# A change to a kernel

A Trainium2 kernel in raw Bass. Each change is traced through the code before it is run; then its result is given, and at the end why.

## The inputs

The reference program's inputs, by name, type and shape:

~~~text
x: float32 [16, 128, 128]
cond_1024: float32 [16, 128]
L0_cond_Wx: float32 [128, 512]
L0_cond_Wh: float32 [128, 512]
L0_cond_b: float32 [512]
L0_attn_Wq: float32 [128, 16, 64]
L0_attn_Wkv_down: float32 [128, 32]
L0_attn_Wk_up: float32 [32, 16, 64]
L0_attn_Wv_up: float32 [32, 16, 64]
L0_attn_Wout: float32 [16, 64, 128]
L0_cond2_Wz: float32 [256, 128]
L0_cond2_bz: float32 [128]
L0_cond2_Wr: float32 [256, 128]
L0_cond2_br: float32 [128]
L0_cond2_Wh: float32 [256, 128]
L0_cond2_bh: float32 [128]
L0_cond2_Wp: float32 [128, 128]
L0_cond2_bp: float32 [128]
L0_ffn_gate_w: float32 [8, 128]
L0_ffn_w1: float32 [8, 128, 512]
L0_ffn_b1: float32 [8, 512]
L0_ffn_w2: float32 [8, 512, 128]
L0_ffn_b2: float32 [8, 128]
~~~

## The kernel

This version passes the check below. Parts that the changes do not touch are left out, as marked.

~~~python
import numpy as np
import concourse.bass as bass
from concourse import mybir
from contextlib import ExitStack
B, T, D = 16, 128, 128
H, HD, LD = 16, 64, 32
E, F = 8, 512
GS = 8
TOK = GS * B
NG = T // GS
TB = 16
NBLK = T // TB
HQ = 4
HG = H // HQ
NU = B // 2
FC = F // 128
NEG = -1.0e30
SH = 256.0
SW = 256.0
SP = SH * SW
W1_STEP = (17, 18, 19, 20, 21, 22, 23, 25)
LAG = 30
LAST = T + LAG
O_S, O_T, O_V = 2, 4, 5
O_P = (10, 13)
NVIS = NBLK + 1
# ... lines 27 to 35 stand in the diff
def half_at(k):
    for h, o in enumerate(O_P):
        q, r = divmod(k - o, TB)
        if r == 0 and 1 <= q <= NBLK:
            return 2 * (q - 1) + h
    return None
def latents_at(k):
    return k // GS - 1 if k % GS == 0 and GS <= k <= T else None
def visit_of(i):
    return (i + 1) // 2, 0 if i == 0 else (i - 1) % 2
def tiles_of(m):
# ... lines 47 to 53 stand in the diff
    groups = {}
    for m in range(NVIS):
# ... lines 56 to 59 left out
        elif m == NVIS - 2:
            for e in range(E):
                groups.setdefault((up_step(m, e) + 3, "A"), []).extend((m, e, tg) for tg in range(n))
        else:
            for at, slot, (e, tg) in DOWNS:
                if tg < n:
# ... lines 66 to 71 stand in the diff
        UP_AT.setdefault(up_step(_m, _e), []).append((_m, _e))
DOWN_AT = down_groups()
ORDER = {}
for _at in sorted(DOWN_AT):
    for _d in DOWN_AT[_at]:
# ... lines 77 to 82 stand in the diff
    f32 = mybir.dt.float32
    f16 = mybir.dt.float16
# ... lines 85 to 87 left out
    AX = mybir.AxisListType
    ctx = ExitStack()
    with ctx:
        def sb(name, shape, dt=f32):
            return ctx.enter_context(nc.sbuf_tensor(name, shape, dt))
        def pb(name, shape, dt=f32):
            return ctx.enter_context(nc.psum_tensor(name, shape, dt))
        def sem(name):
            return ctx.enter_context(nc.semaphore(name))
        ident = sb("ident", [128, 128])
# ... lines 98 to 103 left out
        bias = sb("bias", [128, 2, 128])
# ... lines 105 to 127 left out
        gateW = sb("gateW", [128, E])
        tri = sb("tri", [128, E, E])
# ... lines 130 to 134 left out
        x1T = sb("x1T", [128, T * B])
# ... lines 136 to 138 left out
        g8 = sb("g8", [128, T + 2, B])
        gp = g8[:, T, :]
# ... lines 141 to 150 left out
        gB = sb("gB", [128, B])
        gC = sb("gC", [128, B])
# ... lines 153 to 164 stand in the diff
        hid = sb("hid", [128, NHID, FC, 2 * TOK])
        early = hid[0:HD, :, :, :].rearrange("p s c t -> p (s c t)")
        WqT = early[:, 0:2048].rearrange("p (h d) -> p h d", h=H)
# ... lines 168 to 185 stand in the diff
        pG = pb("pG", [128, 4, GS, B])
        pS = pb("pS", [128, 512])
        pV = pb("pV", [128, 512])
        pC = pb("pC", [128, 512])
        pH = [pb(f"pH{n}", [128, 512]) for n in range(2)]
# ... lines 191 to 203 left out
        cleared = sem("cleared")
# ... lines 205 to 241 left out
        g_prop = sem("g_prop")
        g_p = sem("g_p")
        lat_mm = sem("lat_mm")
        lat_done = sem("lat_done")
        lat_split = sem("lat_split")
        latn_done = sem("latn_done")
# ... lines 248 to 251 left out
        s_mm = sem("s_mm")
        mx_done = sem("mx_done")
# ... lines 254 to 259 stand in the diff
        ot_done = sem("ot_done")
        proj_mm = sem("proj_mm")
        x1_done = sem("x1_done")
        r_mm = sem("r_mm")
        r_copy = sem("r_copy")
        r_low = sem("r_low")
        r_th = sem("r_th")
# ... lines 267 to 273 stand in the diff
        acc_done = sem("acc_done")
        stored = [sem(f"stored{n}") for n in range(6)]
        block = ctx.enter_context(nc.Block())
        def whole(t):
# ... lines 278 to 284 stand in the diff
        V_ = pV[:, 0:256].rearrange("p (j c) -> p j c", j=4)
        def seq(t, p, h):
            return t[:, :].rearrange("p (t b) -> p t b", b=B)[:, TB * p:TB * (p + 1), 8 * h:8 * h + 8].rearrange("p t b -> p b t")
        def bank_of(slot):
# ... lines 289 to 292 left out
        def _(sp):
# ... lines 294 to 317 left out
            for m in range(NVIS - 3, NVIS):
                for tg in range(2):
                    used = slots_used(m, tg) + (tg < len(tiles_of(m)))
                    if used:
                        sp.wait_ge(stored[2 * (m % 3) + tg], 16 * used)
        @block.gpsimd
        def _(pool):
            pool.memset(whole(bias), 0.0).then_inc(cleared, 1)
            pool.memset(whole(gscale), 0.0).then_inc(cleared, 1)
            pool.memset(whole(ind32), 0.0).then_inc(cleared, 1)
            pool.memset(whole(b2), 0.0).then_inc(cleared, 1)
            pool.memset(whole(lT), 0.0).then_inc(cleared, 1)
            pool.wait_ge(loaded_i, 3 * 16)
# ... lines 331 to 340 stand in the diff
                pool.memset(onesP[q:q + 1, :], 1.0).then_inc(set_ones, 1)
            pool.wait_ge(set_ones, 4)
            def split_latents(G):
                c = slice(GS * G, GS * G + GS)
                pool.wait_ge(lat_done, G + 1)
                pool.tensor_copy(lathi[:, :, c], latT[:, :, c]).then_inc(lat_split, 1)
                pool.wait_ge(lat_split, 2 * G + 1)
                pool.tensor_tensor(latlo[:, :, c], latT[:, :, c], lathi[:, :, c], ALU.subtract).then_inc(lat_split, 1)
                pool.wait_ge(lat_split, 2 * G + 2)
            def spread_queries(n):
# ... lines 351 to 353 left out
                if n == 0:
                    pool.wait_ge(cleared, NCLEAR)
                if n >= 2:
                    pool.wait_ge(s_mm, n - 1)
                for q in range(HQ):
                    r = slice(32 * q, 32 * q + 32)
                    pool.tensor_copy(qbd[r, n % 2, :, :, q, :],
# ... lines 361 to 371 stand in the diff
                    split_latents(latents_at(k))
                n = unit_at(k, O_S)
                if unit_at(k + 1, O_S) is not None and (n is None or n + 1 != unit_at(k + 1, O_S)):
# ... lines 375 to 382 stand in the diff
                return nc.tensor.matmul(o, lhsT=lhsT, rhs=rhs, start=start, stop=stop, skip_group_check=True)
            def flat(t):
                return t.rearrange("p a b -> p (a b)")
# ... lines 386 to 403 stand in the diff
                mm(pL[:, :, :, :].rearrange("p g s b -> p (g s b)"), biasP[:, 0, :], ind[:, :], start=True)
                if G == 0:
                    pe.wait_ge(set_lwx, 2)
                    pe.wait_ge(loaded_x0, 16)
                if G == 1:
                    pe.wait_ge(loaded_x, 16)
                for g in range(4):
                    mm(pL[:, g, :, :].rearrange("p s b -> p (s b)"), lWx[:, g, :], xT[:, G * TOK:(G + 1) * TOK])
            def l_step(t):
# ... lines 413 to 420 left out
                for g in range(4):
                    last = mm(pL[:, g, s, :], lWhi[:, g, :], hlo[:, t, :])
                last.then_inc(l_gates, 1)
            def lat_q(G, k):
                hi, lo = (flat(t[:, GS * G + 1:GS * G + GS + 1, :]) for t in (hhi, hlo))
                pe.wait_ge(l_lo, GS * G + GS)
                if G == 0:
# ... lines 428 to 438 stand in the diff
                mm(M, Wkvdlo[:, :], hi).then_inc(lat_mm, 1)
                before_c(k)
                for g in range(HG):
                    Y, heads = pC[:, TOK * g:TOK * (g + 1)], slice(128 * g, 128 * (g + 1))
                    mm(Y, Wqkhi[:, heads], hi, start=True)
                    mm(Y, Wqkhi[:, heads], lo)
                    last = mm(Y, Wqklo[:, heads], hi)
                last.then_inc(q_mm, 1)
            def scores(n):
                p, u = divmod(n, NU)
                L = keys(p)
# ... lines 450 to 453 left out
                if n:
                    pe.wait_ge(exp_done, 4 * n)
                mm(S_of(L)[:, :, L - TB:L], ident16[:, :], cmask[:, :, :], start=True)
                for j in range(4):
                    b = 2 * u + j // 2
                    S = S_of(L)[:, j, :]
                    mm(S, flat(qbd[:, n % 2, 0, j, :, :]), lathi[:, b, 0:L])
                    mm(S, flat(qbd[:, n % 2, 0, j, :, :]), latlo[:, b, 0:L])
                    last = mm(S, flat(qbd[:, n % 2, 1, j, :, :]), lathi[:, b, 0:L])
# ... lines 463 to 487 stand in the diff
                if hh == 0:
                    pe.wait_ge(set_vo, 1)
                before_c(k)
                for g in range(HG):
                    o = OT[:, hh % 2, :, :, :].rearrange("p u (b g) (c t) -> p u b g c t", g=2, c=2)[:, :, :, g // 2, g % 2, :]
                    last = mm(pC[:, 0:TOK], Wvo[:, g, :], o.rearrange("p u b t -> p (u b) t"), start=(g == 0))
                last.then_inc(proj_mm, 1)
            def g_fill(G):
                if G == 0:
                    pe.wait_ge(set_gru, 8)
                else:
                    pe.wait_ge(g_c, GS * G)
                pe.wait_ge(x1_done, 2 * (G // 2) + 2)
                mm(pG[:, :, :, :].rearrange("p g s b -> p (g s b)"), biasP[:, 1, :], ind[:, :], start=True)
                for g in range(3):
                    mm(pG[:, g, :, :].rearrange("p s b -> p (s b)"), gWx[:, g, :], x1T[:, G * TOK:(G + 1) * TOK])
            def g_step(t):
# ... lines 505 to 509 left out
                else:
# ... lines 511 to 515 left out
                    for g in range(2):
                        last = mm(pG[:, g, s, :], gWhi[:, g, :], glo[:, t - 1, :])
                last.then_inc(g_rz, 1)
            def g_candidate(t):
                pe.wait_ge(g_rh, t + 1)
                W = gW1 if t % 4 == 0 else gW2
                mm(pG[:, 2, t % GS, :], W[:, 2, :], gRZ[:, 0, :]).then_inc(g_cand, 1)
            def g_propagate(t):
                pe.wait_ge(g_h, t + 1)
# ... lines 525 to 538 stand in the diff
                W = len(tiles) * TOK
                pe.wait_ge(g_lo, GS * (tiles[-1] + 1))
                if n >= 2:
                    pe.wait_ge(gelu, 2 * (n - 1))
                hi, lo = (flat(t[:, GS * tiles[0]:GS * (tiles[-1] + 1), :]) for t in (ghi, glo))
                for c in range(2):
                    Y, cols = pH[cp][:, 256 * c:256 * c + W], slice(128 * (2 * cp + c), 128 * (2 * cp + c + 1))
                    mm(Y, w1hi[:, e, cols], hi, start=(c == 0))
                    mm(Y, w1hi[:, e, cols], lo)
                    last = mm(Y, w1lo[:, e, cols], hi)
                last.then_inc(up_mm, 1)
            def experts_down(k, slot):
                for at, (m, e, tg) in enumerate(DOWN_AT[(k, slot)]):
                    n = ORDER[(m, e, tg)]
                    pe.wait_ge(gelu, 4 * (E * m + e + 1))
# ... lines 554 to 556 left out
                    if at == 0:
                        before = [ORDER[d] for (j, sl), ds in DOWN_AT.items() if sl == slot and j < k for d in ds]
                        if before:
                            pe.wait_ge(acc_done, max(before) + 1)
# ... lines 561 to 568 stand in the diff
                        last = mm(Y, hid[:, e % NHID, c, TOK * tg:TOK * (tg + 1)], w2[:, e, c, :])
                    last.then_inc(down_mm, 1)
# ... lines 571 to 577 left out
            for k in range(STEPS):
                t, g = k, k - LAG
# ... lines 580 to 585 stand in the diff
                    keep_warm(k, 3)
                if half_at(k) is not None and k % TB == O_P[1]:
                    project(half_at(k), k)
                if latents_at(k) is not None and k % TB == 0:
                    lat_q(latents_at(k), k)
                if (k, "A") in DOWN_AT:
                    experts_down(k, "A")
                if 0 <= g < T:
# ... lines 594 to 614 stand in the diff
                    lat_q(latents_at(k), k)
                if half_at(k) is not None and k % TB != O_P[1]:
# ... lines 617 to 622 stand in the diff
                    pe.wait_ge(loaded_fold, 4 * 16)
                    for h in range(H):
                        last = mm(pH[0][:, LD * h:LD * (h + 1)], WqT[:, h, :], WkT[:, h, :], start=True)
                    last.then_inc(fold_qk, 1)
                if k == 2:
                    for h in range(H):
# ... lines 629 to 636 stand in the diff
                    scores(unit_at(k, O_S))
                if k < LAG:
                    keep_warm(k, 0 if k in (1, 2) else 2)
        @block.scalar
        def _(act):
            A = nc.scalar.activation
            act.dma_start(whole(h0T), a["h0T"]).then_inc(loaded_h, 16)
            act.dma_start(xT[:, 0:TOK], a["xT"][:, 0:TOK]).then_inc(loaded_x0, 16)
# ... lines 645 to 700 left out
            def q_copy(G):
                par, t0 = (G // 2) % 2, GS * (G % 2)
                act.wait_ge(q_mm, G + 1)
                if G >= 4:
                    act.wait_ge(qbd_done, HQ * NU * (G // 2 - 1))
                A(qh[:, par, 0, :, :, t0:t0 + GS], pC[:, :].rearrange("p (g s b) -> p b g s", g=HG, b=B),
                  ACT.Copy, scale=1.0 / SP).then_inc(q_hi, 1)
            def exps(n):
                L = keys(n // NU)
# ... lines 710 to 724 stand in the diff
                if n == 0:
                    act.wait_ge(loaded_moe, 4 * 16)
                if cp == 0 and E * m + e >= NHID:
                    act.wait_ge(down_mm, max(ORDER[(m - 1, e, tg)] for tg in range(len(tiles_of(m - 1)))) + 1)
                W = TOK * len(tiles_of(m))
                for c in range(2):
                    A(hid[:, e % NHID, 2 * cp + c, 0:W], pH[cp][:, 256 * c:256 * c + W], ACT.Gelu,
                      bias=b1[:, e, 2 * cp + c:2 * cp + c + 1], scale=1.0 / SP).then_inc(gelu, 1)
            for k in range(STEPS):
                t, g = k, k - LAG
                if 0 <= g < T:
                    act.wait_ge(g_rz, g + 1)
# ... lines 737 to 776 stand in the diff
            dve.wait_ge(set_bias, 2)
            V.tensor_copy(whole(biasP), whole(bias)).then_inc(set_bias, 1)
            dve.wait_ge(set_bias, 3)
            V.tensor_tensor(bias[64:128, :, :], bias[64:128, :, :], biasP[64:128, :, :], ALU.subtract).then_inc(set_bias, 1)
            dve.wait_ge(set_bias, 4)
            V.tensor_copy(biasP[64:128, :, :], bias[64:128, :, :]).then_inc(set_bias, 1)
            dve.wait_ge(set_bias, 5)
            V.tensor_tensor(bias[96:128, :, :], bias[96:128, :, :], biasP[96:128, :, :], ALU.subtract).then_inc(set_lo, 1)
# ... lines 785 to 787 left out
            for g, half in zip(GATE, HALVES):
                last = V.scalar_tensor_tensor(lWlo[:, g, :], lWh[:, g, :], half * SW, lWhi[:, g, :], ALU.mult, ALU.subtract)
            last.then_inc(set_lo, 1)
            V.scalar_tensor_tensor(hlo[:, 0, :], h0T[:, :], SH, hhi[:, 0, :], ALU.mult, ALU.subtract).then_inc(set_lo, 1)
            def setup(k):
# ... lines 793 to 810 left out
                if k - 1 in W1_STEP:
                    e = W1_STEP.index(k - 1)
                    dve.wait_ge(set_w1hi, e + 1)
                    V.scalar_tensor_tensor(w1lo[:, e, :], w1[:, e, :], SW, w1hi[:, e, :], ALU.mult, ALU.subtract).then_inc(set_w1, 1)
                if k == 4:
                    V.tensor_copy(cmask[:, :, :], mask32[:, :].unsqueeze(1).to_broadcast([128, 4, TB])).then_inc(set_mask, 1)
            def lat_copy(G):
                dve.wait_ge(lat_mm, G + 1)
                if G == 0:
# ... lines 820 to 847 stand in the diff
            def turn_values(n):
                hh, u = divmod(n, 4)
                dve.wait_ge(on_done, n + 1)
                if hh >= 2:
                    dve.wait_ge(proj_mm, hh - 1)
                V.transpose(OT[:, hh % 2, u, :, :], On[:, :, :]).then_inc(ot_done, 1)
            def add_x(hh):
                p, h = divmod(hh, 2)
                dve.wait_ge(proj_mm, hh + 1)
                if hh == 0:
                    dve.wait_ge(loaded_x, 16)
                    dve.wait_ge(loaded_x0, 16)
                V.tensor_tensor(seq(x1T, p, h), pC[:, 0:TOK].rearrange("p (b t) -> p b t", b=8), seq(xT, p, h),
# ... lines 861 to 916 stand in the diff
                    at = T if g % 4 == 0 else g - 1
                    prev, last = g8[:, at, :], T + 1
                    dve.wait_ge(g_tanh, g + 1)
                    V.scalar_tensor_tensor(gRZ[:, :, :], gT[:, :, :], 1.0, g8[:, at:last + 1:last - at, :],
                                           ALU.add, ALU.mult).then_inc(g_rh, 1)
                    V.scalar_tensor_tensor(gA[:, :], gT[:, 1, :], -1.0, prev, ALU.add, ALU.mult).then_inc(g_a, 1)
                if unit_at(k - 1, O_S) is not None:
                    maximum(unit_at(k - 1, O_S))
                if half_at(k) is not None and k % TB == O_P[1]:
                    add_x(half_at(k))
                if 0 <= g < T:
                    dve.wait_ge(g_c, g + 1)
                    V.tensor_tensor(gB[:, :], gRZ[:, 1, :], gC[:, :], ALU.mult).then_inc(g_b, 1)
                    dve.wait_ge(g_b, g + 1)
                    keep = -SH / 2 if g % 4 == 0 else -0.5
                    V.scalar_tensor_tensor(ghi[:, g, :], gA[:, :], keep, gB[:, :], ALU.mult, ALU.add).then_inc(g_hi, 1)
# ... lines 933 to 952 stand in the diff
                    V.tensor_tensor(hfull[:, :], oK[:, :], lC[:, :], ALU.mult).then_inc(l_h, 1)
# ... lines 954 to 975 stand in the diff
    import concourse.bacc as _bacc
    from concourse.bass_utils import run_bass_kernel_spmd as _run
    x = {k: np.asarray(v) for k, v in inputs.items()}
# ... lines 979 to 1020 left out
~~~

## The check

Each version is built for the chip and then run in the instruction-level simulator with its race detector on. The run must end, and the outputs must be finite and agree with the reference within bounds. A version can fail by a data race, a semaphore race, a deadlock, NaN or inf, wrong values, a read of memory that it has not written, or a refusal by the build. The simulator fills memory that was never written with NaN and refuses most reads of bytes that still belong to an earlier tile.

## Change 1, to the kernel above

~~~diff
--- before.py
+++ after.py
@@ -27,9 +27,9 @@
 WARM_END = 42
 NHID = 8
 UPS = tuple(42 + e for e in range(E))
-DOWNS = ((46, "A", (0, 0)), (47, "A", (0, 1)), (49, "A", (1, 0)), (50, "A", (1, 1)), (50, "B", (2, 0)), (50, "B", (2, 1)),
-         (51, "A", (3, 0)), (51, "B", (3, 1)), (51, "B", (4, 0)), (52, "A", (4, 1)), (52, "B", (5, 0)), (53, "B", (5, 1)),
-         (54, "B", (6, 0)), (57, "B", (6, 1)), (59, "B", (7, 0)), (60, "B", (7, 1)))
+DOWNS = ((46, "A", (0, 0)), (47, "A", (1, 0)), (48, "B", (2, 0)), (49, "A", (3, 0)), (50, "A", (4, 0)), (50, "B", (0, 1)),
+         (51, "A", (1, 1)), (51, "B", (2, 1)), (52, "A", (3, 1)), (52, "B", (4, 1)), (53, "B", (5, 0)), (54, "B", (5, 1)),
+         (55, "B", (6, 0)), (57, "B", (6, 1)), (59, "B", (7, 0)), (60, "B", (7, 1)))
 def unit_at(k, o):
     q, u = divmod(k - o, TB)
     return NU * (q - 1) + u if u < NU and 1 <= q <= NBLK else None
@@ -47,7 +47,10 @@
     return [i for i in (2 * m - 1, 2 * m) if 0 <= i < NG]
 def route_step(i):
     m, tg = visit_of(i)
-    return LAST if i == NG - 1 else TB * m + (38 if i == 2 * m else 30)
+    return LAST if i == NG - 1 else TB * m + (30 if i < 2 * m else 44 if 0 < i < NG - 2 else 38)
+def route_stages(i):
+    at = route_step(i)
+    return (at, at + 1, at + 2, at + 2, at + 2) if i >= NG - 2 else (at + 1, at + 2, at + 3, at + 4, at + 5)
 def up_step(m, e):
     return LAST + e if m == NVIS - 1 else 150 + e if m == NVIS - 2 else TB * m + UPS[e]
 def down_groups():
@@ -66,6 +69,7 @@
                     groups.setdefault((TB * m + at, slot), []).append((m, e, tg))
     return groups
 ROUTES = {route_step(i): i for i in range(NG)}
+FIRST, THS, SOFT, PICK, GATES = ({route_stages(i)[n]: i for i in range(NG)} for n in range(5))
 UP_AT = {}
 for _m in range(NVIS):
     for _e in range(E):
@@ -77,6 +81,9 @@
         ORDER[_d] = len(ORDER)
 STEP_OF = {ORDER[_d]: _at for (_at, _slot), _ds in DOWN_AT.items() for _d in _ds}
 STEPS = LAST + 3 + E
+def turned_at(k):
+    n = unit_at(k, O_T)
+    return (n, "C" if n % NU == NU - 1 else "H") if n is not None else None
 def slots_used(m, tg):
     return len([n for n in range(m) if n % 3 == m % 3 and tg < len(tiles_of(n))])
 def build(nc, a, out):
@@ -153,12 +160,14 @@
         latT = sb("latT", [128, B, T])
         lathi = sb("lathi", [128, B, T], f16)
         latlo = sb("latlo", [128, B, T], f16)
-        latN = sb("latN", [128, B, LD + 1])
+        latNhi = sb("latNhi", [128, B, LD + 1], f16)
+        latNlo = sb("latNlo", [128, B, LD + 1], f16)
         qh = sb("qh", [128, 2, 2, B, HG, TB], f16)
         qbd = sb("qbd", [128, 2, 2, 4, HQ, 32], f16)
         mx = sb("mx", [128, 4])
-        P = sb("P", [128, 3, 4, 128])
-        PTs = sb("PTs", [128, 2, 4, 128])
+        P = sb("P", [128, 2, 4, 128])
+        PThi = sb("PThi", [128, 2, 4, 128], f16)
+        PTlo = sb("PTlo", [128, 2, 4, 128], f16)
         rs = sb("rs", [128, 4])
         On = sb("On", [128, 4, LD])
         OT = sb("OT", [128, 2, 4, 4, 32])
@@ -168,18 +177,18 @@
         Wout = early[:, 2048:4096].rearrange("p (h d) -> p h d", h=H)
         WkT = early[:, 4096:4608].rearrange("p (h c) -> p h c", h=H)
         WvT = early[:, 4608:5120].rearrange("p (h c) -> p h c", h=H)
-        lg = sb("lg", [128, E])
-        lmax = sb("lmax", [128, 1])
-        low = sb("low", [128, E])
-        th = sb("th", [128, E])
+        lg = sb("lg", [128, 2, E])
+        lmax = sb("lmax", [128, 2, 1])
+        low = sb("low", [128, 2, E])
+        th = sb("th", [128, 2, E])
         spare = sb("spare", [128, 2])
-        eq = sb("eq", [128, E, E])
-        gt = sb("gt", [128, E, E])
-        rank = sb("rank", [128, E])
-        den = sb("den", [128, E])
-        ex = sb("ex", [128, E])
-        picked = sb("picked", [128, E])
-        sums = sb("sums", [128, 4])
+        eq = sb("eq", [128, 2, E, E])
+        gt = sb("gt", [128, 2, E, E])
+        rank = sb("rank", [128, 2, E])
+        den = sb("den", [128, 2, E])
+        ex = sb("ex", [128, 2, E])
+        picked = sb("picked", [128, 2, E])
+        sums = sb("sums", [128, 2, 4])
         gates = sb("gates", [128, 2, 2, E])
         acc = sb("acc", [128, 3, 2, D])
         pL = pb("pL", [128, 4, GS, B])
@@ -254,6 +263,7 @@
         exp_done = sem("exp_done")
         pt_mm = sem("pt_mm")
         pt_done = sem("pt_done")
+        pt_split = sem("pt_split")
         o_mm = sem("o_mm")
         rs_done = sem("rs_done")
         on_done = sem("on_done")
@@ -267,7 +277,7 @@
         r_cmp = sem("r_cmp")
         r_rank = sem("r_rank")
         r_ranked = sem("r_ranked")
-        route = sem("route")
+        route = [sem(f"route{n}") for n in range(2)]
         up_mm = sem("up_mm")
         gelu = sem("gelu")
         down_mm = sem("down_mm")
@@ -278,7 +288,7 @@
             return t[tuple(slice(None) for _ in t.shape)]
         GATE = (slice(0, 3), slice(3, 4))
         HALVES = (0.5, 1.0)
-        NCLEAR = 10
+        NCLEAR = 12
         PARTS = (0, 64, 96)
         def S_of(L):
             return pS[:, :].rearrange("p (j t) -> p j t", j=4)[:, :, 0:L]
@@ -331,10 +341,12 @@
             pool.tensor_copy(whole(ind), whole(ind32)).then_inc(set_ind, 1)
             pool.memset(whole(P), 0.0).then_inc(cleared, 1)
             pool.memset(whole(qbd), 0.0).then_inc(cleared, 1)
-            pool.memset(whole(latT), 0.0).then_inc(cleared, 1)
-            pool.memset(latN[:, :, LD:LD + 1], 1.0).then_inc(cleared, 1)
+            pool.memset(whole(lathi), 0.0).then_inc(cleared, 1)
+            pool.memset(whole(latlo), 0.0).then_inc(cleared, 1)
+            pool.memset(latNhi[:, :, LD:LD + 1], 1.0).then_inc(cleared, 1)
+            pool.memset(latNlo[:, :, LD:LD + 1], 0.0).then_inc(cleared, 1)
             pool.memset(g8[:, T + 1, :], SH / 2).then_inc(cleared, 1)
-            assert NCLEAR == 10
+            assert NCLEAR == 12
             pool.memset(whole(onesP), 0.0).then_inc(set_ones, 1)
             pool.wait_ge(set_ones, 1)
             for q in PARTS:
@@ -361,11 +373,12 @@
                                      qh[r, p % 2, :, 2 * u:2 * u + 2, :, :].rearrange("p l b (g c) t -> p l (b g) (c t)", g=2)).then_inc(qbd_done, 1)
                 pool.wait_ge(qbd_done, HQ * (n + 1))
             def rank_experts(n):
+                e, g = eq[:, n % 2, :, :], gt[:, n % 2, :, :]
                 pool.wait_ge(r_cmp, 2 * n + 1)
-                pool.tensor_tensor(eq[:, :, :], eq[:, :, :], tri[:, :, :], ALU.mult).then_inc(r_rank, 1)
+                pool.tensor_tensor(e, e, tri[:, :, :], ALU.mult).then_inc(r_rank, 1)
                 pool.wait_ge(r_cmp, 2 * n + 2)
                 pool.wait_ge(r_rank, 2 * n + 1)
-                pool.tensor_tensor(gt[:, :, :], gt[:, :, :], eq[:, :, :], ALU.add).then_inc(r_rank, 1)
+                pool.tensor_tensor(g, g, e, ALU.add).then_inc(r_rank, 1)
                 pool.wait_ge(r_rank, 2 * n + 2)
             for k in range(STEPS):
                 if latents_at(k) is not None:
@@ -375,8 +388,8 @@
                     spread_queries(unit_at(k + 1, O_S))
                 if unit_at(k + 2, O_S) is not None and unit_at(k + 1, O_S) is not None:
                     spread_queries(unit_at(k + 2, O_S))
-                if k in ROUTES:
-                    rank_experts(ROUTES[k])
+                if k in FIRST:
+                    rank_experts(FIRST[k])
         @block.tensor
         def _(pe):
             def mm(o, lhsT, rhs, start=False, stop=True):
@@ -386,18 +399,16 @@
             def keep_warm(k, n):
                 for _ in range(n):
                     mm((pY if k < 5 else pH[0])[:, :], still[:, 0:128], still[:, :], start=True)
-            def bank_c(nq, npj, nr):
+            def before_c(k):
+                nq = len([j for j in range(k) if latents_at(j) is not None])
+                npj = len([j for j in range(k) if half_at(j) is not None])
+                turned = [turned_at(j)[0] for j in range(k) if turned_at(j) is not None and turned_at(j)[1] == "C"]
                 if nq:
                     pe.wait_ge(q_lo, 4 * nq)
                 if npj:
                     pe.wait_ge(x1_done, npj)
-                if nr:
-                    pe.wait_ge(r_copy, 2 * nr)
-            def before_c(k):
-                nq = len([j for j in range(k) if latents_at(j) is not None])
-                npj = len([j for j in range(k) if half_at(j) is not None])
-                nr = len([j for j in range(k) if j in ROUTES])
-                bank_c(nq, npj, nr)
+                if turned:
+                    pe.wait_ge(pt_split, turned[-1] + 1)
             def l_fill(G):
                 if G:
                     pe.wait_ge(l_tanh, GS * G)
@@ -428,11 +439,8 @@
                     pe.wait_ge(set_kvd, 2)
                     pe.wait_ge(set_qk, 1)
                     pe.wait_ge(set_qklo, 1)
-                before = [ORDER[d] for (j, slot), ds in DOWN_AT.items() if slot == "B" and j < k for d in ds]
                 if G:
                     pe.wait_ge(lat_done, G)
-                if before:
-                    pe.wait_ge(acc_done, max(before) + 1)
                 M = pY[:, 3 * TOK:4 * TOK]
                 mm(M, Wkvdhi[:, :], hi, start=True)
                 mm(M, Wkvdhi[:, :], lo)
@@ -463,25 +471,33 @@
                 last.then_inc(s_mm, 1)
             def turn_probs(n, k):
                 pe.wait_ge(exp_done, 4 * (n + 1))
-                if n:
-                    pe.wait_ge(pt_done, n)
-                ups = len([at for at in UP_AT if at < k])
-                if ups:
-                    pe.wait_ge(gelu, 4 * ups)
+                if turned_at(k)[1] == "C":
+                    before_c(k)
+                    bank = pC
+                else:
+                    if n:
+                        pe.wait_ge(pt_split, n)
+                    ups = len([at for at in UP_AT if at < k])
+                    if ups:
+                        pe.wait_ge(gelu, 4 * ups)
+                    bank = pH[1]
                 for j in range(4):
-                    last = nc.tensor.transpose(pH[1][:, 128 * j:128 * (j + 1)], P[:, n % 3, j, :], ident[:, :])
+                    last = nc.tensor.transpose(bank[:, 128 * j:128 * (j + 1)], P[:, n % 2, j, :], ident[:, :])
                 last.then_inc(pt_mm, 1)
             def values(n, k):
                 p, u = divmod(n, NU)
-                pe.wait_ge(pt_done, n + 1)
-                pe.wait_ge(latn_done, p + 1)
+                pe.wait_ge(pt_split, n + 1)
+                pe.wait_ge(latn_done, 2 * (p + 1))
                 if n:
                     pe.wait_ge(on_done, n)
                 before = [ORDER[d] for (j, slot), ds in DOWN_AT.items() if slot == "A" and j < k for d in ds]
                 if before:
                     pe.wait_ge(acc_done, max(before) + 1)
                 for j in range(4):
-                    last = mm(V_[:, j, 0:LD + 1], PTs[:, n % 2, j, :], latN[:, 2 * u + j // 2, :], start=(j == 0))
+                    b = 2 * u + j // 2
+                    mm(V_[:, j, 0:LD + 1], PThi[:, n % 2, j, :], latNhi[:, b, :], start=(j == 0))
+                    mm(V_[:, j, 0:LD + 1], PThi[:, n % 2, j, :], latNlo[:, b, :])
+                    last = mm(V_[:, j, 0:LD + 1], PTlo[:, n % 2, j, :], latNhi[:, b, :])
                 last.then_inc(o_mm, 1)
             def project(hh, k):
                 pe.wait_ge(ot_done, 4 * (hh + 1))
@@ -525,14 +541,15 @@
                 mm(pG[:, 3, (t + 1) % GS, :], gWp[:, :], g8[:, t, :]).then_inc(g_prop, 1)
             def route_x(n, k):
                 pe.wait_ge(g_h, GS * (n + 1))
-                before_c(k)
-                mm(pC[:, 0:E], flat(g8[:, GS * n:GS * (n + 1), :]), gateW[:, :], start=True)
-                nc.tensor.transpose(pC[:, 128:256], x1T[:, n * TOK:(n + 1) * TOK], ident[:, :]).then_inc(r_mm, 1)
+                if n:
+                    pe.wait_ge(r_copy, 2 * n)
+                mm(pV[:, 256:256 + E], flat(g8[:, GS * n:GS * (n + 1), :]), gateW[:, :], start=True)
+                nc.tensor.transpose(pV[:, 384:512], x1T[:, n * TOK:(n + 1) * TOK], ident[:, :]).then_inc(r_mm, 1)
             def expert_up(m, e, cp, k):
                 n = 2 * (E * m + e) + cp
-                turned = len([j for j in range(k + 1) if unit_at(j, O_T) is not None])
+                turned = [turned_at(j)[0] for j in range(k + 1) if turned_at(j) is not None and turned_at(j)[1] == "H"]
                 if cp == 1 and turned:
-                    pe.wait_ge(pt_done, turned)
+                    pe.wait_ge(pt_split, turned[-1] + 1)
                 if n == 0:
                     pe.wait_ge(set_w1, E)
                 tiles = tiles_of(m)
@@ -561,8 +578,6 @@
                         units = len([j for j in range(k) if unit_at(j, O_V) is not None])
                         if slot == "A":
                             pe.wait_ge(on_done, units)
-                        else:
-                            pe.wait_ge(lat_done, len([j for j in range(k + 1) if latents_at(j) is not None]))
                     Y = bank_of(slot)[:, D * at:D * (at + 1)]
                     mm(Y, onesP[:, :], b2P[:, D * e:D * (e + 1)], start=(at == 0))
                     for c in range(FC):
@@ -580,6 +595,8 @@
                 prop = 0 <= g < T - 1 and g % 4 == 3
                 if 0 <= g < T:
                     g_step(g)
+                if unit_at(k, O_T) is not None:
+                    turn_probs(unit_at(k, O_T), k)
                 if unit_at(k, O_V) is not None:
                     values(unit_at(k, O_V), k)
                 elif LAG <= k < WARM_END:
@@ -594,21 +611,18 @@
                     g_candidate(g)
                 if t < T:
                     l_step(t)
-                if unit_at(k, O_T) is not None:
-                    turn_probs(unit_at(k, O_T), k)
+                if (g + 1) % GS == 0 and 0 <= g + 1 < T:
+                    g_fill((g + 1) // GS)
+                    if prop:
+                        g_propagate(g)
+                    prop = False
+                for m, e in UP_AT.get(k, []):
+                    expert_up(m, e, 0, k)
+                if prop and k in UP_AT:
+                    g_propagate(g)
+                    prop = False
                 if (k, "B") in DOWN_AT:
                     experts_down(k, "B")
-                if (g + 1) % GS == 0 and 0 <= g + 1 < T:
-                    if unit_at(k, O_T) is None:
-                        for m, e in UP_AT.get(k, []):
-                            expert_up(m, e, 0, k)
-                    g_fill((g + 1) // GS)
-                if prop and unit_at(k, O_T) is not None:
-                    g_propagate(g)
-                    prop = False
-                if not ((g + 1) % GS == 0 and 0 <= g + 1 < T and unit_at(k, O_T) is None):
-                    for m, e in UP_AT.get(k, []):
-                        expert_up(m, e, 0, k)
                 if prop:
                     g_propagate(g)
                 if latents_at(k) is not None and k % TB != 0:
@@ -617,6 +631,8 @@
                     project(half_at(k), k)
                 if k in ROUTES:
                     route_x(ROUTES[k], k)
+                if t % GS == GS - 1 and t + 1 < T:
+                    l_fill((t + 1) // GS)
                 for m, e in UP_AT.get(k, []):
                     expert_up(m, e, 1, k)
                 if k == 1:
@@ -629,8 +645,6 @@
                         q, hg = h % HQ, h // HQ
                         last = mm(pH[1][32 * q:32 * q + 32, D * hg:D * (hg + 1)], WvT[:, h, :], Wout[:, h, :], start=True)
                     last.then_inc(fold_vo, 1)
-                if t % GS == GS - 1 and t + 1 < T:
-                    l_fill((t + 1) // GS)
                 if k < WARM_END:
                     keep_warm(k, 0 if k in (1, 2) else 2)
                 if unit_at(k, O_S) is not None:
@@ -710,15 +724,16 @@
                 act.wait_ge(mx_done, n + 1)
                 if n == 0:
                     act.wait_ge(cleared, NCLEAR)
-                if n >= 3:
-                    act.wait_ge(pt_mm, n - 2)
+                if n >= 2:
+                    act.wait_ge(pt_mm, n - 1)
                 for j in range(4):
-                    A(P[:, n % 3, j, 0:L], S_of(L)[:, j, :], ACT.Exp, bias=mx[:, j:j + 1]).then_inc(exp_done, 1)
-            def pt_copy(n):
+                    A(P[:, n % 2, j, 0:L], S_of(L)[:, j, :], ACT.Exp, bias=mx[:, j:j + 1]).then_inc(exp_done, 1)
+            def pt_copy(n, k):
                 act.wait_ge(pt_mm, n + 1)
                 if n >= 2:
                     act.wait_ge(o_mm, n - 1)
-                A(PTs[:, n % 2, :, :].rearrange("p j q -> p (j q)"), pH[1][:, :], ACT.Copy).then_inc(pt_done, 1)
+                bank = pC if turned_at(k)[1] == "C" else pH[1]
+                A(PThi[:, n % 2, :, :].rearrange("p j q -> p (j q)"), bank[:, :], ACT.Copy, scale=SH).then_inc(pt_done, 1)
             def activate(m, e, cp):
                 n = 2 * (E * m + e) + cp
                 act.wait_ge(up_mm, n + 1)
@@ -737,40 +752,44 @@
                     A(gT[:, :, :], pG[:, 0:2, g % GS, :], ACT.Tanh, scale=1.0 / SP).then_inc(g_tanh, 1)
                 for m, e in UP_AT.get(k - 1, []):
                     activate(m, e, 0)
+                early = unit_at(k, O_T) is not None and k >= LAG and k - 1 not in UP_AT
+                if early:
+                    pt_copy(unit_at(k, O_T), k)
                 if 0 <= g < T:
                     act.wait_ge(g_cand, g + 1)
                     A(gC[:, :], pG[:, 2, g % GS, :], ACT.Tanh, scale=1.0 / SP).then_inc(g_c, 1)
                 if t < T:
                     act.wait_ge(l_gates, t + 1)
                     A(lT[:, 0:4, :], pL[:, :, t % GS, :], ACT.Tanh, scale=1.0 / SP).then_inc(l_tanh, 1)
+                if unit_at(k, O_T) is not None and not early:
+                    pt_copy(unit_at(k, O_T), k)
                 if unit_at(k - 1, O_S) is not None:
                     exps(unit_at(k - 1, O_S))
                 for m, e in UP_AT.get(k - 1, []):
                     activate(m, e, 1)
+                if 0 <= g < T - 1 and g % 4 == 3:
+                    act.wait_ge(g_prop, g // 4 + 1)
+                    A(gp, pG[:, 3, (g + 1) % GS, :], ACT.Tanh, scale=1.0 / SP).then_inc(g_p, 1)
                 if t < T:
                     act.wait_ge(l_c, t + 1)
                     A(lC[:, :], lT[:, 4, :], ACT.Tanh, scale=0.5).then_inc(l_tc, 1)
                 setup(k)
-                if 0 <= g < T - 1 and g % 4 == 3:
-                    act.wait_ge(g_prop, g // 4 + 1)
-                    A(gp, pG[:, 3, (g + 1) % GS, :], ACT.Tanh, scale=1.0 / SP).then_inc(g_p, 1)
-                if unit_at(k, O_T) is not None:
-                    pt_copy(unit_at(k, O_T))
                 if k % TB == O_S + NU and TB < k < T + 2 * TB:
                     A(spare[:, 0:1], still[:, 0:1], ACT.Gelu)
                 if k % TB == O_S and k <= T + O_S:
                     A(spare[:, 1:2], still[:, 0:1], ACT.Exp)
                 if latents_at(k) is not None:
                     q_copy(latents_at(k))
-                if k - 1 in ROUTES:
-                    n = ROUTES[k - 1]
+                if k in THS:
+                    n = THS[k]
                     act.wait_ge(r_low, n + 1)
-                    A(th[:, :], low[:, :], ACT.Tanh, scale=0.5).then_inc(r_th, 1)
+                    A(th[:, n % 2, :], low[:, n % 2, :], ACT.Tanh, scale=0.5).then_inc(r_th, 1)
         @block.vector
         def _(dve):
             V = nc.vector
             V.memset(whole(still), 0.0).then_inc(set_still, 1)
-            V.memset(latN[:, :, 0:LD], 0.0)
+            V.memset(latNhi[:, :, 0:LD], 0.0)
+            V.memset(latNlo[:, :, 0:LD], 0.0)
             dve.wait_ge(loaded_b, 6 * 16)
             for n in range(2):
                 V.tensor_scalar(bias[:, n, :], bias[:, n, :], gscale[:, n:n + 1], None, ALU.mult).then_inc(set_bias, 1)
@@ -820,28 +839,36 @@
                     dve.wait_ge(cleared, NCLEAR)
                 V.tensor_scalar(latT[:, :, GS * G:GS * G + GS], pY[:, 3 * TOK:4 * TOK].rearrange("p (s b) -> p b s", b=B),
                                 1.0 / SP, None, ALU.mult).then_inc(lat_done, 1)
-            def q_rest(G):
+            def q_rest(G, groups):
                 par, t0 = (G // 2) % 2, GS * (G % 2)
                 dve.wait_ge(q_hi, G + 1)
-                for g in range(HG):
+                for g in groups:
                     V.scalar_tensor_tensor(qh[:, par, 1, :, g, t0:t0 + GS],
                                            pC[:, TOK * g:TOK * (g + 1)].rearrange("p (s b) -> p b s", b=B), 1.0 / SP,
                                            qh[:, par, 0, :, g, t0:t0 + GS], ALU.mult, ALU.subtract).then_inc(q_lo, 1)
-            def turn_latents(p):
+            def turn_latents(p, whole_t, turned):
                 j = p // 2
                 rows = slice(32 * j, 32 * j + 32)
-                dve.wait_ge(lat_done, 2 * p + 2)
+                dve.wait_ge(lat_split, 2 * (2 * p + 2))
                 if p:
                     dve.wait_ge(o_mm, NU * p)
-                V.transpose(latN[rows, :, 0:LD], latT[rows, :, 32 * j:32 * j + 32]).then_inc(latn_done, 1)
+                V.transpose(turned[rows, :, 0:LD], whole_t[rows, :, 32 * j:32 * j + 32]).then_inc(latn_done, 1)
             def maximum(n):
                 dve.wait_ge(s_mm, n + 1)
                 if n:
                     dve.wait_ge(exp_done, 4 * n)
                 V.tensor_reduce(mx[:, :], S_of(keys(n // NU)), AX.X, ALU.max, negate=True).then_inc(mx_done, 1)
-            def normalise(n):
+            def pt_rest(n, k):
+                dve.wait_ge(pt_done, n + 1)
+                if n >= 2:
+                    dve.wait_ge(o_mm, n - 1)
+                bank = pC if turned_at(k)[1] == "C" else pH[1]
+                V.scalar_tensor_tensor(PTlo[:, n % 2, :, :].rearrange("p j q -> p (j q)"), bank[:, :], SH,
+                                       PThi[:, n % 2, :, :].rearrange("p j q -> p (j q)"), ALU.mult, ALU.subtract).then_inc(pt_split, 1)
+            def invert(n):
                 dve.wait_ge(o_mm, n + 1)
                 V.reciprocal(rs[:, :].unsqueeze(2), V_[:, :, LD:LD + 1]).then_inc(rs_done, 1)
+            def normalise(n):
                 dve.wait_ge(rs_done, n + 1)
                 V.tensor_tensor(On[:, :, :], V_[:, :, 0:LD], rs[:, :].unsqueeze(2).to_broadcast([128, 4, LD]),
                                 ALU.mult).then_inc(on_done, 1)
@@ -861,56 +888,72 @@
                                 ALU.add).then_inc(x1_done, 1)
             def route_first(n):
                 m, tg = visit_of(n)
+                h, at = n % 2, 10 * (n // 2)
                 dve.wait_ge(r_mm, n + 1)
-                V.tensor_copy(lg[:, :], pC[:, 0:E]).then_inc(r_copy, 1)
+                V.tensor_copy(lg[:, h, :], pV[:, 256:256 + E]).then_inc(r_copy, 1)
                 if slots_used(m, tg):
                     dve.wait_ge(stored[2 * (m % 3) + tg], 16 * slots_used(m, tg))
-                V.tensor_copy(acc[:, m % 3, tg, :], pC[:, 128:256]).then_inc(r_copy, 1)
+                V.tensor_copy(acc[:, m % 3, tg, :], pV[:, 384:512]).then_inc(r_copy, 1)
                 dve.wait_ge(r_copy, 2 * n + 1)
-                V.tensor_reduce(lmax[:, :], lg[:, :], AX.X, ALU.max).then_inc(route, 1)
-                li, lj = lg[:, :].unsqueeze(2).to_broadcast([128, E, E]), lg[:, :].unsqueeze(1).to_broadcast([128, E, E])
-                V.tensor_tensor(eq[:, :, :], lj, li, ALU.is_equal).then_inc(r_cmp, 1)
-                V.tensor_tensor(gt[:, :, :], lj, li, ALU.is_gt).then_inc(r_cmp, 1)
-                dve.wait_ge(route, 10 * n + 1)
-                V.tensor_scalar(low[:, :], lg[:, :], lmax[:, 0:1], None, ALU.subtract).then_inc(r_low, 1)
+                V.tensor_reduce(lmax[:, h, :], lg[:, h, :], AX.X, ALU.max).then_inc(route[h], 1)
+                li, lj = lg[:, h, :].unsqueeze(2).to_broadcast([128, E, E]), lg[:, h, :].unsqueeze(1).to_broadcast([128, E, E])
+                V.tensor_tensor(eq[:, h, :, :], lj, li, ALU.is_equal).then_inc(r_cmp, 1)
+                V.tensor_tensor(gt[:, h, :, :], lj, li, ALU.is_gt).then_inc(r_cmp, 1)
+                dve.wait_ge(route[h], at + 1)
+                V.tensor_scalar(low[:, h, :], lg[:, h, :], lmax[:, h, 0:1], None, ALU.subtract).then_inc(r_low, 1)
             def route_soft(n):
-                at = 10 * n
+                h, at = n % 2, 10 * (n // 2)
                 dve.wait_ge(r_th, n + 1)
-                V.tensor_scalar(den[:, :], th[:, :], -1.0, 1.0, ALU.mult, ALU.add).then_inc(route, 1)
-                dve.wait_ge(route, at + 2)
-                V.reciprocal(den[:, :], den[:, :]).then_inc(route, 1)
-                dve.wait_ge(route, at + 3)
-                V.scalar_tensor_tensor(ex[:, :], th[:, :], 1.0, den[:, :], ALU.add, ALU.mult).then_inc(route, 1)
+                V.tensor_scalar(den[:, h, :], th[:, h, :], -1.0, 1.0, ALU.mult, ALU.add).then_inc(route[h], 1)
+                dve.wait_ge(route[h], at + 2)
+                V.reciprocal(den[:, h, :], den[:, h, :]).then_inc(route[h], 1)
+                dve.wait_ge(route[h], at + 3)
+                V.scalar_tensor_tensor(ex[:, h, :], th[:, h, :], 1.0, den[:, h, :], ALU.add, ALU.mult).then_inc(route[h], 1)
             def route_pick(n):
-                at = 10 * n
-                dve.wait_ge(route, at + 4)
-                V.tensor_reduce(sums[:, 0:1], ex[:, :], AX.X, ALU.add).then_inc(route, 1)
+                h, at = n % 2, 10 * (n // 2)
+                dve.wait_ge(route[h], at + 4)
+                V.tensor_reduce(sums[:, h, 0:1], ex[:, h, :], AX.X, ALU.add).then_inc(route[h], 1)
                 dve.wait_ge(r_rank, 2 * n + 2)
-                V.tensor_reduce(rank[:, :], gt[:, :, :], AX.X, ALU.add).then_inc(r_ranked, 1)
+                V.tensor_reduce(rank[:, h, :], gt[:, h, :, :], AX.X, ALU.add).then_inc(r_ranked, 1)
                 dve.wait_ge(r_ranked, n + 1)
-                V.scalar_tensor_tensor(picked[:, :], rank[:, :], 2.0, ex[:, :], ALU.is_lt, ALU.mult).then_inc(route, 1)
-                dve.wait_ge(route, at + 6)
-                V.tensor_reduce(sums[:, 1:2], picked[:, :], AX.X, ALU.add).then_inc(route, 1)
+                V.scalar_tensor_tensor(picked[:, h, :], rank[:, h, :], 2.0, ex[:, h, :], ALU.is_lt, ALU.mult).then_inc(route[h], 1)
+                dve.wait_ge(route[h], at + 6)
+                V.tensor_reduce(sums[:, h, 1:2], picked[:, h, :], AX.X, ALU.add).then_inc(route[h], 1)
             def route_gates(n):
                 m, tg = visit_of(n)
-                at = 10 * n
-                dve.wait_ge(route, at + 7)
-                V.scalar_tensor_tensor(sums[:, 2:3], sums[:, 0:1], 1.0e-9, sums[:, 1:2], ALU.mult, ALU.add).then_inc(route, 1)
-                dve.wait_ge(route, at + 8)
-                V.reciprocal(sums[:, 3:4], sums[:, 2:3]).then_inc(route, 1)
-                dve.wait_ge(route, at + 9)
-                V.tensor_scalar(gates[:, m % 2, tg, :], picked[:, :], sums[:, 3:4], None, ALU.mult).then_inc(route, 1)
+                h, at = n % 2, 10 * (n // 2)
+                dve.wait_ge(route[h], at + 7)
+                V.scalar_tensor_tensor(sums[:, h, 2:3], sums[:, h, 0:1], 1.0e-9, sums[:, h, 1:2], ALU.mult, ALU.add).then_inc(route[h], 1)
+                dve.wait_ge(route[h], at + 8)
+                V.reciprocal(sums[:, h, 3:4], sums[:, h, 2:3]).then_inc(route[h], 1)
+                dve.wait_ge(route[h], at + 9)
+                V.tensor_scalar(gates[:, m % 2, tg, :], picked[:, h, :], sums[:, h, 3:4], None, ALU.mult).then_inc(route[h], 1)
             def combine(k, slot):
                 dve.wait_ge(down_mm, ORDER[DOWN_AT[(k, slot)][-1]] + 1)
                 for at, (m, e, tg) in enumerate(DOWN_AT[(k, slot)]):
                     if e == 0:
                         i = tiles_of(m)[tg]
-                        dve.wait_ge(route, 10 * (i + 1))
+                        dve.wait_ge(route[i % 2], 10 * (i // 2 + 1))
                         dve.wait_ge(r_copy, 2 * (i + 1))
                     else:
                         dve.wait_ge(acc_done, ORDER[(m, e - 1, tg)] + 1)
                     V.scalar_tensor_tensor(acc[:, m % 3, tg, :], bank_of(slot)[:, D * at:D * (at + 1)], gates[:, m % 2, tg, e:e + 1],
                                            acc[:, m % 3, tg, :], ALU.mult, ALU.add).then_inc(acc_done, 1)
+            def between(k):
+                if unit_at(k, O_T) is not None:
+                    pt_rest(unit_at(k, O_T), k)
+                if unit_at(k, O_V) is not None:
+                    normalise(unit_at(k, O_V))
+                    turn_values(unit_at(k, O_V))
+                if (k, "A") in DOWN_AT:
+                    combine(k, "A")
+                for stage, part in ((FIRST, route_first), (SOFT, route_soft), (PICK, route_pick), (GATES, route_gates)):
+                    if k in stage and stage[k] < NG - 2:
+                        part(stage[k])
+                if TB < k <= T + O_S + 1 and k % TB == O_S:
+                    turn_latents(k // TB - 1, lathi, latNhi)
+                if TB < k <= T + O_S + 1 and k % TB == O_S + 1:
+                    turn_latents(k // TB - 1, latlo, latNlo)
             for k in range(STEPS):
                 t, g = k, k - LAG
                 if 0 <= g < T:
@@ -933,20 +976,21 @@
                     V.scalar_tensor_tensor(g8[:, g, :], gA[:, :], keep, gB[:, :], ALU.mult, ALU.add).then_inc(g_h, 1)
                     dve.wait_ge(g_h, g + 1)
                     V.tensor_tensor(glo[:, g, :], g8[:, g, :], ghi[:, g, :], ALU.subtract).then_inc(g_lo, 1)
-                if unit_at(k, O_V) is not None:
-                    normalise(unit_at(k, O_V))
-                if latents_at(k - 1) is not None:
-                    q_rest(latents_at(k - 1))
                 if t < T:
                     dve.wait_ge(l_tanh, t + 1)
                     V.scalar_tensor_tensor(lP[:, :, :], lT[:, 0:2, :], 1.0, lT[:, 3:5, :], ALU.add, ALU.mult).then_inc(l_mul, 1)
                     V.tensor_scalar(oK[:, :], lT[:, 2, :], SH / 2, SH / 2, ALU.mult, ALU.add)
+                if unit_at(k, O_V) is not None:
+                    invert(unit_at(k, O_V))
+                if t < T:
                     dve.wait_ge(l_mul, t + 1)
                     V.scalar_tensor_tensor(lT[:, 4, :], lP[:, 1, :], 0.5, lP[:, 0, :], ALU.mult, ALU.add).then_inc(l_c, 1)
-                if (k, "A") in DOWN_AT:
-                    combine(k, "A")
-                if unit_at(k, O_V) is not None:
-                    turn_values(unit_at(k, O_V))
+                if k >= LAG:
+                    between(k)
+                if latents_at(k - 1) is not None:
+                    q_rest(latents_at(k - 1), range(HG) if k % TB == 1 else range(0, HG // 2))
+                if latents_at(k - 2) is not None and k % TB != 2:
+                    q_rest(latents_at(k - 2), range(HG // 2, HG))
                 if t < T:
                     dve.wait_ge(l_tc, t + 1)
                     V.tensor_tensor(hhi[:, t + 1, :], oK[:, :], lC[:, :], ALU.mult).then_inc(l_hi, 1)
@@ -954,22 +998,15 @@
                     dve.wait_ge(l_h, t + 1)
                     V.tensor_tensor(hlo[:, t + 1, :], hfull[:, :], hhi[:, t + 1, :], ALU.subtract).then_inc(l_lo, 1)
                 setup(k)
+                if k < LAG:
+                    between(k)
                 if half_at(k) is not None and k % TB != O_P[1]:
                     add_x(half_at(k))
                 if latents_at(k) is not None:
                     lat_copy(latents_at(k))
-                if k % TB == 1 and TB < k <= T + 1:
-                    turn_latents(k // TB - 1)
-                if k in ROUTES:
-                    route_first(ROUTES[k])
-                if k - 2 in ROUTES:
-                    route_soft(ROUTES[k - 2])
-                for n, part in ((ROUTES.get(k - 3), route_pick), (ROUTES.get(k - 4), route_gates)):
-                    if n is not None and n < NG - 2:
-                        part(n)
-                if ROUTES.get(k - 2, 0) >= NG - 2:
-                    route_pick(ROUTES[k - 2])
-                    route_gates(ROUTES[k - 2])
+                for stage, part in ((FIRST, route_first), (SOFT, route_soft), (PICK, route_pick), (GATES, route_gates)):
+                    if k in stage and stage[k] >= NG - 2:
+                        part(stage[k])
                 if (k, "B") in DOWN_AT:
                     combine(k, "B")
 def kernel(**inputs):
~~~

### Trace

1. The hunks, in order.
 - DOWNS: the order and slots of the expert down products (`pV` as A, apparently `pY` as B).
 - `route_step`, `route_stages`, FIRST..GATES: steps of the routing parts.
 - `turned_at`: unit 7 of each pass transposes through `pC`, the others through `pH[1]`.
 - Buffers: `latN` and `PTs` become fp16 hi/lo pairs, `P` goes from 3 to 2 slots, routing scratch gets a parity dimension.
 - Semaphores: `pt_split` is new and `route` becomes two. NCLEAR becomes 12.
 - Pool: new memsets and `rank_experts` by parity.
 - PE: `before_c` changes; `lat_q` loses its `acc_done` wait and `experts_down` its `lat_done` wait; `route_x` moves from `pC` to `pV[:, 256:264]` and `pV[:, 384:512]`; turn, up, propagate and `l_fill` are reordered.
 - ACT: `pt_copy` and the `g_p` copy move.
 - DVE: `pt_rest`, `invert`, a split `q_rest`, `turn_latents` twice, `between`.

2. NCLEAR. The old memsets are bias, gscale, ind32, b2, lT, P, qbd, latT, latN, g8: 10. Dropping latT and latN and adding lathi, latlo, latNhi, latNlo gives 12. The count agrees.

3. Does Pool's `split_latents(0)` overwrite `lathi` before the memset lands? It waits `lat_done >= 1`, and `lat_copy(0)` waits `cleared, NCLEAR`. This closes. `latT` needs no memset, because only columns written by `lat_copy` are read.

4. `turn_latents`. At k=18 and 19, p=0, it waits `lat_split >= 4`: two splits for each of G=0 and 1. At k=130 and 131, p=7, it waits 32. `values` waits `latn_done >= 2*(p+1)`, two increments per pass. For even p it reads 32 columns whose later half Pool fills afterwards; those splits wait for a later `lat_copy`, which follows on the DVE queue. The rewrite waits `o_mm >= 8p`. This closes.

5. Probabilities. `exps(n)` rewrites `P[n % 2]` after `pt_mm >= n - 1`, so unit n-2 has been transposed. `PThi` and `PTlo` wait `o_mm >= n - 1`. `pt_rest` has one PSUM input and follows `pt_done`. Both halves carry SH; the denominator column is 1 in `latNhi` and 0 in `latNlo`, so the scale cancels in `normalise`. Values hold.

6. `pC` at k%16=11 (unit 7). `before_c` waits for the step-8 `q_lo`, all four groups (two at step 9, two at step 10), and `x1_done` of the step-10 projection. The projection at step 13 waits `pt_split` of unit 7. `pC` is ordered as a whole bank.

7. `pH[1]`. `turn_probs` waits `pt_split >= n` and `gelu >= 4*ups`; `expert_up` with cp 1 waits `pt_split` of the last H unit. At k%16=10 that PE wait needs `pt_rest` of the same step, which needs transposes and gate, score and value products that PE issues earlier. No cycle appears. `g_propagate` follows `expert_up` cp 0, whose `gelu` wait is fed on ACT before its `g_cand` wait. No cycle appears there either.

8. Routing counts. Each tile adds 1+3+3+3 = 10 to `route[n % 2]`, matching `at = 10 * (n // 2)`. Tiles 0 to 3 route at 38, 46, 60, 62, increasing. Tile 2's gates come at 65 and its first combine, (50,"B",(0,1)) for m=1, is at 66. The e order holds for tg 0 (46, 47, 48, 49, 50, 53, 55, 59) and tg 1 (50B, 51A, 51B, 52A, 52B, 54, 57, 60). Late tiles 14 and 15 route at 150 and 158 with stages at, at+1, at+2. Counts close.

9. `pY`. Two waits left: `lat_q` no longer waits `acc_done` of slot B, and `experts_down` B no longer waits `lat_done`. The body of `bank_of` is left out, but those removed waits paired slot B with `pY`. Columns are disjoint: M is 384:512, and each printed B entry uses 0:128. Are PE and DVE still kept apart by bank?
 At k=48, `lat_q(5)` writes M. In the same PE step come `g_candidate(18)`, `l_step(48)`, `expert_up(0,6,0)`, then `experts_down(48,"B")` for (0,2,0). Its printed waits are `gelu >= 12` (up at 44, activated at 45) and, if any, earlier slot-B `acc_done`. On DVE, `lat_copy(5)` reads `pY[:, 384:512]` near the end of step 48. The `g_rh` that PE waits on is issued before it. Nothing printed orders the PE write after that DVE read.

10. `pV`, the same question. At k=60, `values` runs for unit 15 and `route_x(2, 60)` later in the same step writes `pV[:, 256:264]` and `pV[:, 384:512]`. Its waits are `g_h >= 24` and `r_copy >= 4`, both met earlier. On DVE, `invert` and `normalise` of unit 15 read `V_`, which is `pV[:, 0:256]`. Between the two on PE stand `g_candidate` (waits `g_rh`, issued before `invert`), `l_step` and a down product; none waits `rs_done` or `on_done`. So the PE write and the DVE reads of one bank have no order.

11. A third place. `route_x(1)` runs at 46 and `route_first(1)` reads `pV` on DVE at 47, while `experts_down(47,"A")` writes `pV[:, 0:128]`. The latter waits `on_done` and earlier A `acc_done`, not `r_copy`.

12. Do disjoint columns excuse this? For bytes and written bits, yes: each PE accumulation group is issued without a break, and start only clears bits of finished groups. For the bank, no. The Trainium skill's PSUM page says TensorE writing and VectorE reading one bank and quadrant together is a `PSUM_COLLISION`, disjoint columns included, with wrong data read, and asks for a guard by bank and quadrant. All 128 partitions are used on both sides, so no quadrant separates them.

13. Weighing. Counts, buffer reuse, precision and queue order hold. The faults are unordered same-bank PE and DVE accesses, met in step order at 47 (`pV`), 48 (`pY`) and 60 (`pV`). If races were judged by bytes alone, the version would pass. Since the check counts bank conflicts and the removed waits were exactly the bank guards, the forecast is a data race.

Verdict before the run: it fails with a data race (chance of passing: 40 in 100).

### Result

The version failed with a data race.

~~~text
PsumBankConflict: PSUM bank conflict (core 0): DVE READ(pV) and the earlier PE WRITE(pV) both use PSUM bank 3, partitions 0-31, and nothing orders them: the earlier instruction is PE instruction #1145 and engine DVE is only synchronized with PE instructions through #1143.
Prior Instruction I-2084 :  PE Matmult out=[dt.float32@pV_set+384:[[512, 128], [1, 128]]] in=[dt.float32@ident_set:[[128, 128], [1, 128]], dt.float32@x1T_set:[[2048, 128], [1, 128]]] start_tensor_calc=True stop_tensor_calc=True is_transpose=True tile_size=(128, 128) tile_position=(0, 0)  update:S[r_mm]++1
Current Instruction I-12242 : DVE Reciprocal wait:S[o_mm]>=10 out=[dt.float32@rs_set:[[4, 128], [1, 4]]] in=[dt.float32@pV_set+32:[[512, 128], [64, 4]]]  update:S[rs_done]++1
~~~

## Trying a fix

Step 10 found it; here at step 38, `route_x(0, 38)` against `invert(9)`, which waits `o_mm` 10. A repair needs `pV` guards both ways, with `route_first` moved to the route's own step lest they close a cycle, plus step 9's removed waits for slot B, likely `pY`.

~~~diff
--- before.py
+++ after.py
@@ -51,5 +51,5 @@
 def route_stages(i):
     at = route_step(i)
-    return (at, at + 1, at + 2, at + 2, at + 2) if i >= NG - 2 else (at + 1, at + 2, at + 3, at + 4, at + 5)
+    return (at, at + 1, at + 2, at + 2, at + 2) if i >= NG - 2 else (at, at + 2, at + 3, at + 4, at + 5)
 def up_step(m, e):
     return LAST + e if m == NVIS - 1 else 150 + e if m == NVIS - 2 else TB * m + UPS[e]
@@ -442,4 +442,7 @@
                 if G:
                     pe.wait_ge(lat_done, G)
+                before = [ORDER[d] for (j, slot), ds in DOWN_AT.items() if slot == "B" and j < k for d in ds]
+                if before:
+                    pe.wait_ge(acc_done, max(before) + 1)
                 M = pY[:, 3 * TOK:4 * TOK]
                 mm(M, Wkvdhi[:, :], hi, start=True)
@@ -489,4 +492,7 @@
                 pe.wait_ge(pt_split, n + 1)
                 pe.wait_ge(latn_done, 2 * (p + 1))
+                routed = len([j for j in range(k) if j in ROUTES])
+                if routed:
+                    pe.wait_ge(r_copy, 2 * routed)
                 if n:
                     pe.wait_ge(on_done, n)
@@ -544,4 +550,8 @@
                 if n:
                     pe.wait_ge(r_copy, 2 * n)
+                pe.wait_ge(on_done, len([j for j in range(k + 1) if unit_at(j, O_V) is not None]))
+                before = [ORDER[d] for (j, slot), ds in DOWN_AT.items() if slot == "A" and j <= k for d in ds]
+                if before:
+                    pe.wait_ge(acc_done, max(before) + 1)
                 mm(pV[:, 256:256 + E], flat(g8[:, GS * n:GS * (n + 1), :]), gateW[:, :], start=True)
                 nc.tensor.transpose(pV[:, 384:512], x1T[:, n * TOK:(n + 1) * TOK], ident[:, :]).then_inc(r_mm, 1)
@@ -579,4 +589,7 @@
                         if slot == "A":
                             pe.wait_ge(on_done, units)
+                            pe.wait_ge(r_copy, 2 * len([j for j in range(k) if j in ROUTES]))
+                        else:
+                            pe.wait_ge(lat_done, len([j for j in range(k + 1) if latents_at(j) is not None]))
                     Y = bank_of(slot)[:, D * at:D * (at + 1)]
                     mm(Y, onesP[:, :], b2P[:, D * e:D * (e + 1)], start=(at == 0))
~~~

`route_x` now follows `normalise` and the slot-A `combine` of its own step, both ahead of `route_first` on DVE. Later `values` and slot-A products follow both `r_copy` increments. At step 48 the slot-B product waits for `lat_copy(5)`, which DVE reaches without it. The main risk is a deadlock through a left-out wait, or another fault hidden behind the first; the printed orders show no cycle, so a pass is likelier than not. Chance of passing: 80 in 100.

The patched version passed the check.

The run confirms that the reported pair is ordered and that the added waits close no cycle; the patched version was not run on a chip. The patch cures the fault by guarding `pV` in both directions. It gives up the one-step delay of `route_first` for tiles 0 to 13, and overlap on `pV`. The slot-B waits guess at the left-out `bank_of`, and no run tested them alone.

## Why change 1 failed

The rule is bank by quadrant, given by the message and the Trainium skill's PSUM page. That page measured error 1004 and wrong reads even at disjoint columns, so an overlapping run on a chip would be harmed. Before the change the routing writes went to `pC`, behind `before_c(k)`, whose waits on `q_lo`, `x1_done` and `r_copy` covered that bank's earlier readers.

The trace in hindsight. Step 10 decided it, with step 12's bank rule; it names the reported mechanism at a later step.

Step 10, "At k=60, `values` runs for unit 15": 60-5=55 gives q=3, u=7, so unit 23; unit 15 runs at 44. Its "a down product" is false too: no group of `DOWN_AT` falls at 60, because the entry at 60 is for a second tile and visit 0 has only one. What stands there is `expert_up(1, 2, 0, 60)`, which waits neither `rs_done` nor `on_done`, so the missing order it found at 60 holds.

Step 11, "A third place", is false: at 47 `combine(47, "A")` waits `down_mm` before `route_first(1)` reads, so that down write is ordered first.

Step 13, "met in step order at 47", is false for the same reason; the first reported is k=38, tile 0 and unit 9.

Step 7, "`g_propagate` follows `expert_up` cp 0", is false where `g_fill` runs in the same step: at k=45, `g_propagate(15)` comes before `expert_up(0, 3, 0, 45)`. The run of the patched version found no cycle there.

Step 9's `pY` race was never reported by a run. It assumes that the left-out `bank_of` maps B to `pY`; the patched version restores both removed waits, `acc_done` in `lat_q` and `lat_done` in `experts_down`, so its pass does not show whether they were needed.

To carry over. When a matmul output moves into a PSUM bank that another engine already uses, list step by step from the first use the accesses of both engines that share the bank and a quadrant, reads of the new output included. For each pair on different engines, find the waits and queue order that put one before the other, even at disjoint columns.
